# Parallel attention and top-two mixture of experts with layer normalisation

A Trainium2 kernel in raw Bass, and a series of changes to it. Each change is traced through the code, then its result is given.

The kernel walks blocks of 512 tokens, and the expert steps of block `i` (`NCH`, 32 per block) are interleaved with the attention scores of block `i + 1`. TensorE multiplies into eight PSUM banks (`up_ps`, `y_ps`, `s_ps`), VectorE and ScalarE empty them, VectorE does norms, gates and maxima, ScalarE runs the exponentials and Gelu, and GpSimd makes the low halves of `h` and the residuals. SP changes layouts by storing to DRAM scratch tensors such as `q_dram` and `o_dram` and loading them back, so `o_sb` returns as `num` and `den`. Most products are split into high and low parts to keep precision. The order between engines and transfers comes from semaphores; past the setup, their awaited counts grow by a fixed amount per block.

## The inputs

The reference program's inputs, by name, type and shape:

~~~text
L0_attn_x: float32 [32, 256, 128]
L0_attn_Wq: float32 [128, 128]
L0_attn_bq: float32 [128]
L0_attn_Wk: float32 [128, 128]
L0_attn_bk: float32 [128]
L0_attn_Wv: float32 [128, 128]
L0_attn_bv: float32 [128]
L0_attn_Wl: float32 [128, 128]
L0_attn_bl: float32 [128]
L0_attn_Wo: float32 [128, 128]
L0_attn_bo: float32 [128]
L0_ffn_gate_w: float32 [128, 8]
L0_ffn_gate_b: float32 [8]
L0_ffn_w1: float32 [8, 128, 512]
L0_ffn_b1: float32 [8, 512]
L0_ffn_w2: float32 [8, 512, 128]
L0_ffn_b2: float32 [8, 128]
L0_ffn_ln_g: float32 [128]
L0_ffn_ln_b: float32 [128]
~~~

## The kernel

This version passes the check below.

~~~python
from contextlib import ExitStack
import numpy as np
import concourse.bass as bass
from concourse import mybir
from concourse.alu_op_type import AluOpType as ALU
F32 = mybir.dt.float32
F32R = mybir.dt.float32r
ACT = mybir.ActivationFunctionType
AX = mybir.AxisListType
P = 128
D = 128
SEQ = 256
BLK = 512
T = BLK // P
H = 16
HD = D // H
PL = H // 4
E = 8
FF = 512
FC = FF // P
NCH = E * FC
EPS = 1e-5
TEMP = 0.9
SCALE = 1.0 / float(np.sqrt(HD))
RING = 10
HRING = 4
LAG = 8
PSLOTS = 2
UNITS = H
MAX0 = 8
NORM_AT = 4
WO_AT = 8
MT_AT = 28
STAGE = 6
DOWN_AT = (-1, -1, -1, 0, 1, 2, 3, 4)
GT_AT = 1
ACCT_AT = 6
XT_AT = 8
QK_AT = 11
UP0_AT = 13
def build(nc, x, wq, bq, wk, bk, wv, bv, wl, wlp, bl, blp, wo, bo, gate_w, gate_b, w1, b1t, w2, b2t,
          ln_g, ln_b, out):
    NB = x.shape[0] * x.shape[1] // BLK
    x_blk = x.rearrange("(b s) (p u) d -> b p s (u d)", s=2, u=2)
    out_blk = out.rearrange("(b s) (p u) d -> b p s (u d)", s=2, u=2)
    with ExitStack() as ctx:
        def sb(name, shape, dt=F32):
            return ctx.enter_context(nc.sbuf_tensor(name, shape, dt))
        def ps(name, shape):
            return ctx.enter_context(nc.psum_tensor(name, shape, F32))
        def sem(name):
            return ctx.enter_context(nc.semaphore(name))
        q_dram = nc.dram_tensor("q_dram", [4, 32, PL, BLK], F32).ap()
        k_dram = nc.dram_tensor("k_dram", [4, 32, PL, BLK], F32).ap()
        m_dram = nc.dram_tensor("m_dram", [4, PL, BLK], F32).ap()
        g_dram = nc.dram_tensor("g_dram", [E, BLK], F32).ap()
        o_dram = nc.dram_tensor("o_dram", [4, 32, PL, BLK], F32).ap()
        w1_hi, w1_lo = sb("w1_hi", [P, NCH, P], F32R), sb("w1_lo", [P, NCH, P], F32R)
        w2_hi, w2_lo = sb("w2_hi", [P, NCH, P], F32R), sb("w2_lo", [P, NCH, P], F32R)
        wq_hi, wq_lo = sb("wq_hi", [P, D], F32R), sb("wq_lo", [P, D], F32R)
        wk_hi, wk_lo = sb("wk_hi", [P, D], F32R), sb("wk_lo", [P, D], F32R)
        wv_hi, wv_lo = sb("wv_hi", [P, D], F32R), sb("wv_lo", [P, D], F32R)
        gw_hi, gw_lo = sb("gw_hi", [P, E], F32R), sb("gw_lo", [P, E], F32R)
        wo_sb = sb("wo_sb", [P, D])
        cols = sb("cols", [P, 4])
        bv_col = sb("bv_col", [P, 1])
        b1_sb = sb("b1_sb", [P, NCH])
        b2_sb = sb("b2_sb", [P, E])
        gb_bc = sb("gb_bc", [P, E])
        v_bias = sb("v_bias", [P, D])
        res_bias = sb("res_bias", [P, D])
        lng_bc = sb("lng_bc", [P, D])
        ident = sb("ident", [P, P])
        gw_raw = sb("gw_raw", [P, E])
        before = sb("before", [P, E, E])
        pause = sb("pause", [P, 1])
        half = sb("half", [P, T])
        x_sb = sb("x_sb", [P, T, D])
        stats, mv, vare, rstd = sb("stats", [P, T, 6]), sb("mv", [P, T, 2]), sb("vare", [P, T]), sb("rstd", [P, T])
        xn = sb("xn", [P, T, D])
        xT_next = sb("xT_next", [P, 2, BLK], F32R)
        xT = sb("xT", [P, 2, BLK], F32R)
        Qs, Ks = sb("Qs", [P, PL, BLK], F32R), sb("Ks", [P, PL, BLK], F32R)
        V1 = sb("V1", [P, T, H, 2 * HD])
        mx = sb("mx", [P, T, H])
        mT = sb("mT", [H, BLK], F32R)
        prob = sb("prob", [P, PSLOTS, 2, BLK])
        o_sb = sb("o_sb", [P, PL, BLK])
        num, den = sb("num", [P, BLK]), sb("den", [P, BLK])
        xres, base = sb("xres", [P, T, D]), sb("base", [P, T, D])
        z, gexp, gate = sb("z", [P, T, E]), sb("gexp", [P, T, E]), sb("gate", [P, T, E])
        keep, gmax, gsum = sb("keep", [P, T, E]), sb("gmax", [P, T]), sb("gsum", [P, T])
        cmp_a, cmp_b = sb("cmp_a", [P, T, E, E]), sb("cmp_b", [P, T, E, E])
        gT = sb("gT", [E, BLK])
        G = sb("G", [P, E, BLK])
        h = sb("h", [P, HRING, BLK])
        h_hi, h_lo = sb("h_hi", [P, RING, BLK], F32R), sb("h_lo", [P, RING, BLK], F32R)
        q_hl, k_hl = h_hi[:, STAGE:STAGE + 2, :], h_hi[:, STAGE + 2:STAGE + 4, :]
        y_g, accT = sb("y_g", [P, BLK]), sb("accT", [P, BLK])
        stats2, mv2, vare2, rstd2 = sb("stats2", [P, T, 6]), sb("mv2", [P, T, 2]), sb("vare2", [P, T]), sb("rstd2", [P, T])
        fin = sb("fin", [P, T, D])
        up_ps = ps("up_ps", [P, 2, BLK])
        y_ps = ps("y_ps", [P, 2, BLK])
        s_ps = ps("s_ps", [P, 2, 2, BLK])
        a_ps, b_ps = y_ps[:, 0, :], y_ps[:, 1, :]
        mT_ps = s_ps[0:H, 0, 0, :]
        w_in = sem("w_in")
        stage_in = [sem("stage_in0"), sem("stage_in1")]
        stage_used = sem("stage_used")
        small_ready = sem("small_ready")
        const_ready = sem("const_ready")
        dve_const = sem("dve_const")
        w_hi_done = sem("w_hi_done")
        setup_pe = sem("setup_pe")
        x_in = sem("x_in")
        ln1_step = sem("ln1_step")
        rstd_ready = sem("rstd_ready")
        xn_ready = sem("xn_ready")
        xres_ready = sem("xres_ready")
        xT_ps_ready = sem("xT_ps_ready")
        xT_step = sem("xT_step")
        qkvg_ps = sem("qkvg_ps")
        strips_set = sem("strips_set")
        strips_stored = sem("strips_stored")
        qk_split = sem("qk_split")
        v_ready = sem("v_ready")
        z_step = sem("z_step")
        keep_step = sem("keep_step")
        qk_stored = sem("qk_stored")
        qk_loaded = sem("qk_loaded")
        scores_ready = sem("scores_ready")
        max_done = sem("max_done")
        mT_ps_ready = sem("mT_ps_ready")
        mT_ready = sem("mT_ready")
        m_stored = sem("m_stored")
        m_loaded = sem("m_loaded")
        exp_done = sem("exp_done")
        av_done = sem("av_done")
        o_out = sem("o_out")
        o_stored = sem("o_stored")
        o_loaded = sem("o_loaded")
        norm_step = sem("norm_step")
        wo_ps_ready = sem("wo_ps_ready")
        base_ready = sem("base_ready")
        gexp_ready = sem("gexp_ready")
        gate_step = sem("gate_step")
        gT_ps_ready = sem("gT_ps_ready")
        gT_ready = sem("gT_ready")
        g_stored = sem("g_stored")
        g_loaded = sem("g_loaded")
        xT_moved = sem("xT_moved")
        up_done = sem("up_done")
        gelu_done = sem("gelu_done")
        lo_done = sem("lo_done")
        down_done = sem("down_done")
        acc_step = sem("acc_step")
        accT_ps_ready = sem("accT_ps_ready")
        ln2_step = sem("ln2_step")
        rstd2_ready = sem("rstd2_ready")
        fin_step = sem("fin_step")
        out_done = sem("out_done")
        W_SMALL = 16 * 18
        LN1, LN2, ZST, KEEP, GST, NORM = 3, 4, 3, 6, 4, 2
        ACC = 2 * E
        def unit(n):
            return n // 4, n % 2 * 2, n // 2 % 2
        def has_max_unit(n):
            return MAX0 <= n < MAX0 + UNITS
        w1_v = w1.rearrange("e d f -> d e f")
        w2_v = w2.rearrange("e (c p) d -> p (e c) d", p=P)
        halves = [w1_v[:, 0:4, :], w1_v[:, 4:8, :], w2_v[:, 0:16, :], w2_v[:, 16:32, :]]
        block = ctx.enter_context(nc.Block())
        @block.sync
        def _(sp):
            for dst, src in ((cols[:, 0:1], bq), (cols[:, 1:2], bk), (cols[:, 2:3], blp), (bv_col[:, :], bv),
                             (xn[:, 0, :], wq), (xn[:, 1, :], wk), (xn[:, 2, :], wv), (xn[:, 3, :], wl),
                             (xres[:, 0, :], wlp), (wo_sb[:, :], wo), (gw_raw[:, :], gate_w), (b1_sb[:, :], b1t),
                             (b2_sb[:, :], b2t), (gb_bc[:, :], gate_b.partition_broadcast(P)),
                             (xres[:, 1, :], bl.partition_broadcast(P)), (res_bias[:, :], bo.partition_broadcast(P)),
                             (xres[:, 2, :], ln_b.partition_broadcast(P)), (lng_bc[:, :], ln_g.partition_broadcast(P))):
                sp.dma_start(dst, src).then_inc(w_in, 16)
            sp.dma_start(x_sb[:, :, :].rearrange("p (s u) d -> p s (u d)", s=2), x_blk[0]).then_inc(x_in, 16)
            for n in range(2):
                sp.dma_start(G[:, 4 * n:4 * n + 4, :], halves[n]).then_inc(stage_in[n], 16)
            def store_qk():
                for dram, t, src in ((q_dram, q_hl, (0, 0, 1)), (k_dram, k_hl, (0, 1, 0))):
                    for c in range(3):
                        sp.dma_start(dram[:, 8 * c:8 * c + 8, :, :].rearrange("j r g n -> (r g) j n"),
                                     t[:, src[c], :].bitcast(F32)).then_inc(qk_stored, 16)
            def load_qk():
                sp.dma_start(Qs[:, :, :].bitcast(F32), q_dram.rearrange("j r g n -> (j r) g n")).then_inc(qk_loaded, 16)
                sp.dma_start(Ks[:, :, :].bitcast(F32), k_dram.rearrange("j r g n -> (j r) g n")).then_inc(qk_loaded, 16)
            def block_moves(b, x_next, first=False, last=False):
                s = (lambda v: v) if isinstance(b, int) else sp.snap
                w_split, w_qks, w_max = s(b * 4 + 8), s(b * 96 + 192), s(b + 1)
                w_16, w_scores = s(b * 16 + 16), s(b * 2 * UNITS + 2 * UNITS)
                w_olast = s(b * 4 + 4)
                w_acc, w_up, w_xt = s(b * ACC), s(b * NCH), s(b * 2 + 2)
                sp.wait_ge(mT_ready, w_max)
                sp.dma_start(m_dram.rearrange("j g n -> (j g) n"), mT[:, :].bitcast(F32)).then_inc(m_stored, 16)
                sp.wait_ge(m_stored, w_16)
                sp.dma_start(Qs[24:P:32, :, :].bitcast(F32), m_dram).then_inc(m_loaded, 16)
                sp.wait_ge(xn_ready, w_max)
                sp.wait_ge(xres_ready, w_max)
                sp.dma_start(x_sb[:, :, :].rearrange("p (s u) d -> p s (u d)", s=2), x_next).then_inc(x_in, 16)
                if not first:
                    sp.wait_ge(up_done, w_up)
                else:
                    sp.wait_ge(xT_step, w_xt)
                sp.dma_start(xT[:, :, :].bitcast(F32), xT_next[:, :, :].bitcast(F32)).then_inc(xT_moved, 16)
                sp.wait_ge(gT_ready, w_max)
                sp.dma_start(g_dram, gT[:, :]).then_inc(g_stored, 16)
                sp.wait_ge(g_stored, w_16)
                if not first:
                    sp.wait_ge(acc_step, w_acc)
                sp.dma_start(G[:, :, :], g_dram.partition_broadcast(P)).then_inc(g_loaded, 16)
                if not last:
                    sp.wait_ge(qk_split, w_split)
                    store_qk()
                sp.wait_ge(o_out, w_olast)
                sp.dma_start(o_dram.rearrange("j r g n -> (j r) g n"), o_sb[:, :, :]).then_inc(o_stored, 16)
                if not last:
                    sp.wait_ge(qk_stored, w_qks)
                    sp.wait_ge(scores_ready, w_scores)
                    load_qk()
                sp.wait_ge(o_stored, w_16)
                sp.dma_start(num[:, :], o_dram[:, 0:8, :, :].rearrange("j r g n -> (r g) j n")).then_inc(o_loaded, 16)
                sp.dma_start(den[:, :], o_dram[:, 8:16, :, :].rearrange("j r g n -> (r g) j n")).then_inc(o_loaded, 16)
            sp.wait_ge(strips_set, 1)
            sp.dma_start(q_dram.rearrange("j r g n -> (j r) g n"), Ks[:, :, :].bitcast(F32)).then_inc(strips_stored, 16)
            sp.dma_start(k_dram.rearrange("j r g n -> (j r) g n"), Ks[:, :, :].bitcast(F32)).then_inc(strips_stored, 16)
            sp.wait_ge(strips_stored, 32)
            sp.wait_ge(qk_split, 4)
            store_qk()
            sp.wait_ge(qk_stored, 96)
            load_qk()
            block_moves(0, x_blk[1], first=True)
            with sp.Fori(0, NB - 2) as i:
                block_moves(i + 1, x_blk[2:NB][i])
            block_moves(NB - 1, x_blk[NB - 1], last=True)
        @block.gpsimd
        def _(pool):
            nc.gpsimd.memset(ident[:, :], 0.0)
            nc.gpsimd.memset(before[:, :, :], 1.0)
            nc.gpsimd.memset(half[:, :], -0.5).then_inc(const_ready, 1)
            pool.wait_ge(const_ready, 1)
            nc.gpsimd.affine_select(out=ident[:, :], in_=ident[:, :], compare_op=ALU.not_equal, fill=1.0,
                                    base=0, pattern=[[-1, P]], channel_multiplier=1).then_inc(const_ready, 1)
            nc.gpsimd.affine_select(out=before[:, :, :], in_=before[:, :, :], compare_op=ALU.is_gt, fill=0.0,
                                    base=0, pattern=[[1, E], [-1, E]], channel_multiplier=0).then_inc(const_ready, 1)
            pool.wait_ge(const_ready, 3)
            def rstd_of(b):
                pool.wait_ge(ln1_step, b * LN1 + 3)
                nc.gpsimd.tensor_tensor(rstd[:, :], vare[:, :], half[:, :], ALU.pow).then_inc(rstd_ready, 1)
            def residual(b, first):
                if not first:
                    pool.wait_ge(base_ready, b)
                pool.wait_ge(x_in, b * 16 + 16)
                nc.gpsimd.tensor_tensor(xres[:, :, :], x_sb[:, :, :], res_bias[:, :].unsqueeze(1).broadcast_to((P, T, D)),
                                        ALU.add).then_inc(xres_ready, 1)
            def low_part(b, n):
                pool.wait_ge(gelu_done, b * 2 * NCH + 2 * n + 2)
                if n >= RING:
                    pool.wait_ge(down_done, b * NCH + n - RING + 1)
                nc.gpsimd.tensor_tensor(h_lo[:, n % RING, :], h[:, n % HRING, :], h_hi[:, n % RING, :].bitcast(F32),
                                        ALU.subtract).then_inc(lo_done, 1)
            def rstd2_of(b):
                pool.wait_ge(ln2_step, b * LN2 + 3)
                nc.gpsimd.tensor_tensor(rstd2[:, :], vare2[:, :], half[:, :], ALU.pow).then_inc(rstd2_ready, 1)
            def result(b):
                pool.wait_ge(ln2_step, b * LN2 + 4)
                nc.gpsimd.tensor_tensor(fin[:, :, :], fin[:, :, :], lng_bc[:, :].unsqueeze(1).broadcast_to((P, T, D)),
                                        ALU.mult).then_inc(fin_step, 1)
                pool.wait_ge(fin_step, b * 2 + 1)
                nc.gpsimd.tensor_tensor(fin[:, :, :], fin[:, :, :], base[:, :, :], ALU.add).then_inc(fin_step, 1)
            pool.sem_inc(out_done, 16)
            pool.wait_ge(small_ready, 1)
            rstd_of(0)
            residual(0, True)
            rstd_of(1)
            with pool.Fori(0, NB - 1) as i:
                for n in range(NCH):
                    low_part(i, n)
                    if n == WO_AT + 1:
                        residual(i + 1, False)
                rstd_of(i + 2)
                rstd2_of(i)
                result(i)
            for n in range(NCH):
                low_part(NB - 1, n)
            rstd2_of(NB - 1)
            result(NB - 1)
        @block.scalar
        def _(act):
            act.wait_ge(small_ready, 1)
            def gate_exp(b):
                act.wait_ge(z_step, b * ZST + 2)
                nc.scalar.activation(gexp[:, :, :], z[:, :, :], ACT.Exp, scale=1.0 / TEMP).then_inc(gexp_ready, 1)
            def softmax_exp(b, n):
                act.wait_ge(scores_ready, b * 2 * UNITS + UNITS + n + 1)
                if n >= PSLOTS:
                    act.wait_ge(av_done, b * UNITS + n - PSLOTS + 1)
                nc.scalar.activation(prob[:, n % PSLOTS], s_ps[:, n % 2], ACT.Exp, scale=SCALE).then_inc(exp_done, 1)
            def gelu(b, n, stage_free):
                act.wait_ge(up_done, b * NCH + n + 1)
                if n >= HRING:
                    act.wait_ge(lo_done, b * NCH + n - HRING + 1)
                nc.scalar.activation(h[:, n % HRING, :], up_ps[:, n % 2, :], ACT.Gelu, bias=b1_sb[:, n:n + 1]).then_inc(gelu_done, 1)
                if n == STAGE:
                    act.wait_ge(*stage_free)
                if n >= RING:
                    act.wait_ge(down_done, b * NCH + n - RING + 1)
                nc.scalar.activation(h_hi[:, n % RING, :], up_ps[:, n % 2, :], ACT.Gelu, bias=b1_sb[:, n:n + 1]).then_inc(gelu_done, 1)
            def softmax_phase(b):
                gate_exp(b)
                for n in range(UNITS):
                    softmax_exp(b, n)
            def store_out(b):
                act.wait_ge(fin_step, b * 2 + 2)
                act.dma_start(out_blk[b], fin[:, :, :].rearrange("p (s u) d -> p s (u d)", s=2)).then_inc(out_done, 16)
            for n in range(2):
                act.wait_ge(stage_used, n + 1)
                act.dma_start(G[:, 4 * n:4 * n + 4, :].rearrange("p a (b c) -> p (a b) c", c=P),
                              halves[2 + n]).then_inc(stage_in[n], 16)
            softmax_phase(0)
            with act.Fori(0, NB - 1) as i:
                for n in range(NCH):
                    gelu(i, n, (qk_stored, i * 96 + 192))
                softmax_phase(i + 1)
                store_out(i)
            for n in range(NCH):
                gelu(NB - 1, n, (qk_split, NB * 4 + 4))
            store_out(NB - 1)
            act.wait_ge(out_done, 16 * NB + 16)
        @block.vector
        def _(dve):
            def setup():
                count = [0]
                def step(ins):
                    count[0] += 1
                    ins.then_inc(dve_const, 1)
                def stepped():
                    dve.wait_ge(dve_const, count[0])
                nc.vector.memset(Ks[:, :, :].bitcast(F32), -1.0).then_inc(strips_set, 1)
                nc.vector.memset(up_ps[:, :, :], 0.0)
                step(nc.vector.memset(V1[:, :, :, HD:2 * HD], 1.0))
                dve.wait_ge(w_in, W_SMALL)
                step(nc.vector.tensor_copy(base[:, 0, :], bv_col[:, :].broadcast_to((P, D))))
                assert count[0] == 2
                nc.vector.tensor_copy(wq_hi[:, :], xn[:, 0, :])
                step(nc.vector.tensor_copy(gw_hi[:, :], gw_raw[:, :]))
                stepped()
                nc.vector.tensor_tensor(wq_lo[:, :], xn[:, 0, :], wq_hi[:, :].bitcast(F32), ALU.subtract)
                nc.vector.tensor_tensor(gw_lo[:, :], gw_raw[:, :], gw_hi[:, :].bitcast(F32), ALU.subtract)
                nc.vector.tensor_tensor(res_bias[:, :], res_bias[:, :], xres[:, 2, :], ALU.add)
                dve.wait_ge(setup_pe, 1)
                nc.vector.tensor_copy(base[:, 1:3, :], a_ps[:, 0:2 * D].rearrange("p (a b) -> p a b", a=2)).then_inc(dve_const, 1)
                count[0] += 1
                assert count[0] == 4
                dve.wait_ge(setup_pe, 2)
                nc.vector.tensor_copy(wk_hi[:, :], b_ps[:, 0:D])
                step(nc.vector.tensor_copy(wv_hi[:, :], b_ps[:, D:2 * D]))
                stepped()
                nc.vector.tensor_tensor(wk_lo[:, :], b_ps[:, 0:D], wk_hi[:, :].bitcast(F32), ALU.subtract)
                nc.vector.tensor_tensor(wv_lo[:, :], b_ps[:, D:2 * D], wv_hi[:, :].bitcast(F32), ALU.subtract)
                nc.vector.tensor_tensor(v_bias[:, :], b_ps[:, 2 * D:3 * D], xres[:, 1, :], ALU.add)
                nc.vector.tensor_tensor(cols[:, 3:4], b_ps[:, 3 * D:3 * D + 1], cols[:, 2:3], ALU.add).then_inc(small_ready, 1)
                dve.wait_ge(small_ready, 1)
            def split_w(n):
                stage = G[:, 4 * (n % 2):4 * (n % 2) + 4, :].rearrange("p a (b c) -> p (a b) c", c=P)
                hi, lo = ((w1_hi, w1_lo), (w2_hi, w2_lo))[n // 2]
                at = slice(16 * (n % 2), 16 * (n % 2) + 16)
                dve.wait_ge(stage_in[n % 2], 16 * (n // 2) + 16)
                nc.vector.tensor_copy(hi[:, at, :], stage).then_inc(w_hi_done, 1)
                dve.wait_ge(w_hi_done, n + 1)
                nc.vector.tensor_tensor(lo[:, at, :], stage, hi[:, at, :].bitcast(F32), ALU.subtract).then_inc(stage_used, 1)
            def norm_stats(b, src, st, agg, ve, steps, per):
                for t in range(T):
                    last = nc.vector.bn_stats(st[:, t, :], src(t))
                last.then_inc(steps, 1)
                dve.wait_ge(steps, b * per + 1)
                nc.vector.memset(pause[:, :], 0.0)
                for t in range(T):
                    last = nc.vector.bn_aggr(agg[:, t, :], st[:, t, :])
                last.then_inc(steps, 1)
                dve.wait_ge(steps, b * per + 2)
                nc.vector.tensor_scalar(ve[:, :], agg[:, :, 1], EPS, None, ALU.add).then_inc(steps, 1)
            def ln1_stats(b):
                dve.wait_ge(x_in, b * 16 + 16)
                norm_stats(b, lambda t: x_sb[:, t, :], stats, mv, vare, ln1_step, LN1)
            def ln1_apply(b):
                dve.wait_ge(rstd_ready, b + 1)
                for t in range(T):
                    last = nc.vector.tensor_scalar(xn[:, t, :], x_sb[:, t, :], mv[:, t, 0:1], rstd[:, t:t + 1],
                                                   ALU.subtract, ALU.mult)
                last.then_inc(xn_ready, 1)
            def take_xT(b, first):
                dve.wait_ge(xT_ps_ready, b + 1)
                if not first:
                    dve.wait_ge(xT_moved, b * 16)
                nc.vector.tensor_copy(xT_next[:, 0, :], b_ps).then_inc(xT_step, 1)
                dve.wait_ge(xT_step, b * 2 + 1)
                nc.vector.tensor_tensor(xT_next[:, 1, :], b_ps, xT_next[:, 0, :].bitcast(F32),
                                        ALU.subtract).then_inc(xT_step, 1)
            def split_qk(b):
                for m, (ps_, bias, hl) in enumerate(((a_ps, cols[:, 0:1], q_hl), (b_ps, cols[:, 3:4], k_hl))):
                    dve.wait_ge(qkvg_ps, b * 4 + m + 1)
                    nc.vector.tensor_scalar(hl[:, 0, :], ps_, bias, None, ALU.add).then_inc(qk_split, 1)
                    dve.wait_ge(qk_split, b * 4 + 2 * m + 1)
                    nc.vector.scalar_tensor_tensor(hl[:, 1, :], ps_, bias, hl[:, 0, :].bitcast(F32), ALU.add,
                                                   ALU.subtract).then_inc(qk_split, 1)
            def take_v(b, first):
                dve.wait_ge(qkvg_ps, b * 4 + 3)
                nc.vector.tensor_tensor(V1[:, :, :, 0:HD], a_ps.rearrange("p (t h d) -> p t h d", t=T, h=H),
                                        v_bias[:, :].rearrange("p (h d) -> p h d", h=H).unsqueeze(1).broadcast_to((P, T, H, HD)),
                                        ALU.add).then_inc(v_ready, 1)
            def take_logits(b):
                dve.wait_ge(qkvg_ps, b * 4 + 4)
                nc.vector.tensor_tensor(z[:, :, :], b_ps[:, 0:T * E].rearrange("p (t e) -> p t e", t=T),
                                        gb_bc[:, :].unsqueeze(1).broadcast_to((P, T, E)), ALU.add).then_inc(z_step, 1)
                dve.wait_ge(z_step, b * ZST + 1)
                nc.vector.tensor_reduce(gmax[:, :], z[:, :, :], axis=AX.X, op=ALU.max).then_inc(keep_step, 1)
                mine = z[:, :, :].unsqueeze(3).broadcast_to((P, T, E, E))
                other = z[:, :, :].unsqueeze(2).broadcast_to((P, T, E, E))
                nc.vector.tensor_tensor(cmp_a[:, :, :, :], other, mine, ALU.is_equal).then_inc(keep_step, 1)
                nc.vector.tensor_tensor(cmp_b[:, :, :, :], other, mine, ALU.is_gt).then_inc(keep_step, 1)
                dve.wait_ge(keep_step, b * KEEP + 2)
                nc.vector.tensor_tensor(cmp_a[:, :, :, :].rearrange("p t e f -> p t (e f)"),
                                        cmp_a[:, :, :, :].rearrange("p t e f -> p t (e f)"),
                                        before[:, :, :].rearrange("p e f -> p (e f)").unsqueeze(1).broadcast_to((P, T, E * E)),
                                        ALU.mult).then_inc(keep_step, 1)
                dve.wait_ge(keep_step, b * KEEP + 4)
                nc.vector.tensor_tensor(cmp_a[:, :, :, :], cmp_a[:, :, :, :], cmp_b[:, :, :, :], ALU.add).then_inc(keep_step, 1)
                dve.wait_ge(keep_step, b * KEEP + 5)
                nc.vector.tensor_reduce(keep[:, :, :], cmp_a[:, :, :, :], axis=AX.X, op=ALU.add).then_inc(keep_step, 1)
                nc.vector.tensor_tensor(z[:, :, :], z[:, :, :], gmax[:, :].unsqueeze(2).broadcast_to((P, T, E)),
                                        ALU.subtract).then_inc(z_step, 1)
                dve.wait_ge(keep_step, b * KEEP + 6)
                nc.vector.tensor_scalar(keep[:, :, :], keep[:, :, :], 1.5, None, ALU.is_lt).then_inc(z_step, 1)
            def take_max(b, n):
                g, j, s = unit(n)
                dve.wait_ge(scores_ready, b * 2 * UNITS + n + 1)
                heads = slice(4 * j + g, 4 * j + g + 5, 4)
                nc.vector.tensor_reduce(mx[:, 2 * s:2 * s + 2, heads].rearrange("p u j -> p j u"),
                                        s_ps[:, n % 2].rearrange("p j (u k) -> p j u k", u=2),
                                        axis=AX.X, op=ALU.max).then_inc(max_done, 1)
            def take_mT(b, first):
                dve.wait_ge(mT_ps_ready, b + 1)
                if not first:
                    dve.wait_ge(m_stored, b * 16)
                nc.vector.tensor_copy(mT[:, :], mT_ps).then_inc(mT_ready, 1)
            def gates(b):
                dve.wait_ge(gexp_ready, b + 1)
                nc.vector.tensor_tensor(gexp[:, :, :], gexp[:, :, :], keep[:, :, :], ALU.mult).then_inc(gate_step, 1)
                dve.wait_ge(gate_step, b * GST + 1)
                nc.vector.tensor_reduce(gsum[:, :], gexp[:, :, :], axis=AX.X, op=ALU.add).then_inc(gate_step, 1)
                dve.wait_ge(gate_step, b * GST + 2)
                nc.vector.reciprocal(gsum[:, :], gsum[:, :]).then_inc(gate_step, 1)
                dve.wait_ge(gate_step, b * GST + 3)
                nc.vector.tensor_tensor(gate[:, :, :], gexp[:, :, :], gsum[:, :].unsqueeze(2).broadcast_to((P, T, E)),
                                        ALU.mult).then_inc(gate_step, 1)
            def take_gT(b, first):
                dve.wait_ge(gT_ps_ready, b + 1)
                if not first:
                    dve.wait_ge(g_stored, b * 16)
                nc.vector.tensor_copy(gT[:, :], up_ps[0:E, 1, :]).then_inc(gT_ready, 1)
            def take_o(b, g, first):
                dve.wait_ge(av_done, b * UNITS + 4 * g + 4)
                if g == 0 and not first:
                    dve.wait_ge(o_stored, b * 16)
                nc.vector.tensor_copy(o_sb[:, g, :], up_ps[:, g % 2, :]).then_inc(o_out, 1)
            def attn_norm(b):
                dve.wait_ge(o_loaded, b * 32 + 32)
                nc.vector.reciprocal(den[:, :], den[:, :]).then_inc(norm_step, 1)
                dve.wait_ge(norm_step, b * NORM + 1)
                nc.vector.tensor_tensor(num[:, :], num[:, :], den[:, :], ALU.mult).then_inc(norm_step, 1)
            def attn_add(b):
                dve.wait_ge(wo_ps_ready, b + 1)
                dve.wait_ge(xres_ready, b + 1)
                dve.wait_ge(lo_done, b * NCH + 1)
                nc.vector.tensor_tensor(base[:, :, :], b_ps.rearrange("p (t d) -> p t d", t=T), xres[:, :, :],
                                        ALU.add).then_inc(base_ready, 1)
            def gate_y(b, e):
                if e == 0:
                    dve.wait_ge(g_loaded, b * 16 + 16)
                dve.wait_ge(down_done, b * NCH + FC * (e + 1))
                if e >= 2:
                    dve.wait_ge(acc_step, b * ACC + 2 * e - 1)
                dst = accT[:, :] if e == 0 else y_g[:, :]
                nc.vector.scalar_tensor_tensor(dst, y_ps[:, e % 2, :], b2_sb[:, e:e + 1], G[:, e, :], ALU.add, ALU.mult).then_inc(acc_step, 1)
            def add_y(b, e):
                if e == 0:
                    return
                dve.wait_ge(acc_step, b * ACC + 2 * e)
                nc.vector.tensor_tensor(accT[:, :], accT[:, :], y_g[:, :], ALU.add).then_inc(acc_step, 2 if e == E - 1 else 1)
            def ln2_stats(b):
                dve.wait_ge(accT_ps_ready, b + 1)
                norm_stats(b, lambda t: a_ps[:, t * D:(t + 1) * D], stats2, mv2, vare2, ln2_step, LN2)
            def ln2_apply(b):
                dve.wait_ge(rstd2_ready, b + 1)
                dve.wait_ge(out_done, b * 16 + 16)
                for t in range(T):
                    last = nc.vector.tensor_scalar(fin[:, t, :], a_ps[:, t * D:(t + 1) * D], mv2[:, t, 0:1],
                                                   rstd2[:, t:t + 1], ALU.subtract, ALU.mult)
                last.then_inc(ln2_step, 1)
            setup()
            ln1_stats(0)
            ln1_apply(0)
            take_xT(0, True)
            split_qk(0)
            take_v(0, True)
            take_logits(0)
            for n in range(4):
                split_w(n)
            for n in range(UNITS):
                take_max(0, n)
            take_mT(0, True)
            gates(0)
            take_gT(0, True)
            ln1_stats(1)
            ln1_apply(1)
            take_o(0, 0, True)
            take_o(0, 1, True)
            take_xT(1, False)
            take_o(0, 2, True)
            split_qk(1)
            take_o(0, 3, True)
            with dve.Fori(0, NB - 1) as i:
                for n in range(NCH):
                    if n == 1:
                        take_v(i + 1, False)
                        take_logits(i + 1)
                    if n == NORM_AT:
                        attn_norm(i)
                    if n == WO_AT:
                        attn_add(i)
                    if n > LAG and (n - LAG) % FC == 0:
                        gate_y(i, (n - LAG) // FC - 1)
                    if has_max_unit(n):
                        take_max(i + 1, n - MAX0)
                    if n > LAG and (n - LAG) % FC == 0:
                        add_y(i, (n - LAG) // FC - 1)
                    if n == MT_AT:
                        take_mT(i + 1, False)
                gate_y(i, E - 3)
                add_y(i, E - 3)
                gates(i + 1)
                gate_y(i, E - 2)
                add_y(i, E - 2)
                take_gT(i + 1, False)
                ln1_stats(i + 2)
                take_o(i + 1, 0, False)
                gate_y(i, E - 1)
                add_y(i, E - 1)
                ln1_apply(i + 2)
                ln2_stats(i)
                take_o(i + 1, 1, False)
                ln2_apply(i)
                take_xT(i + 2, False)
                take_o(i + 1, 2, False)
                split_qk(i + 2)
                take_o(i + 1, 3, False)
            last_b = NB - 1
            attn_norm(last_b)
            attn_add(last_b)
            for e in range(E):
                gate_y(last_b, e)
                add_y(last_b, e)
            ln2_stats(last_b)
            ln2_apply(last_b)
        @block.tensor
        def _(pe):
            def split_product(dst, w_hi, w_lo, m_hi, m_lo, first=True, last=True):
                nc.tensor.matmul(dst, w_hi, m_hi, start=first, stop=False)
                nc.tensor.matmul(dst, w_lo, m_hi, start=False, stop=False)
                return nc.tensor.matmul(dst, w_hi, m_lo, start=False, stop=last)
            def setup():
                pe.wait_ge(const_ready, 3)
                pe.wait_ge(w_in, W_SMALL)
                nc.tensor.transpose(a_ps[:, 0:D], xn[:, 1, :], ident[:, :])
                nc.tensor.transpose(a_ps[:, D:2 * D], xn[:, 2, :], ident[:, :]).then_inc(setup_pe, 1)
                pe.wait_ge(dve_const, 4)
                nc.tensor.matmul(b_ps[:, 0:D], base[:, 1, :], xres[:, 0, :], start=True, stop=True)
                nc.tensor.matmul(b_ps[:, D:2 * D], base[:, 2, :], xn[:, 3, :], start=True, stop=True)
                nc.tensor.matmul(b_ps[:, 2 * D:3 * D], base[:, 0, :], xn[:, 3, :], start=True, stop=True)
                nc.tensor.matmul(b_ps[:, 3 * D:3 * D + 1], xres[:, 0, :], cols[:, 1:2], start=True, stop=True).then_inc(setup_pe, 1)
                pe.wait_ge(small_ready, 1)
            def make_xT(b, b_ps_used=None):
                if b_ps_used is not None:
                    pe.wait_ge(*b_ps_used)
                pe.wait_ge(xn_ready, b + 1)
                for t in range(T):
                    last = nc.tensor.transpose(b_ps[:, t * P:(t + 1) * P], xn[:, t, :], ident[:, :])
                last.then_inc(xT_ps_ready, 1)
            def make_qk(b, a_ps_used=None):
                pe.wait_ge(xT_step, b * 2 + 2)
                if a_ps_used is not None:
                    pe.wait_ge(*a_ps_used)
                split_product(a_ps, wq_hi[:, :], wq_lo[:, :], xT_next[:, 0, :], xT_next[:, 1, :]).then_inc(qkvg_ps, 1)
                split_product(b_ps, wk_hi[:, :], wk_lo[:, :], xT_next[:, 0, :], xT_next[:, 1, :]).then_inc(qkvg_ps, 1)
            def make_v_logits(b):
                pe.wait_ge(qk_split, b * 4 + 2)
                for t in range(T):
                    tok = slice(t * P, (t + 1) * P)
                    last = split_product(a_ps[:, tok], xT_next[:, 0, tok], xT_next[:, 1, tok], wv_hi[:, :], wv_lo[:, :])
                last.then_inc(qkvg_ps, 1)
                pe.wait_ge(qk_split, b * 4 + 4)
                for t in range(T):
                    tok = slice(t * P, (t + 1) * P)
                    last = split_product(b_ps[:, t * E:(t + 1) * E], xT_next[:, 0, tok], xT_next[:, 1, tok], gw_hi[:, :], gw_lo[:, :])
                last.then_inc(qkvg_ps, 1)
            def max_scores(b, n):
                g, j, s = unit(n)
                if n == 0:
                    pe.wait_ge(qk_loaded, b * 32 + 32)
                if n >= 2:
                    pe.wait_ge(max_done, b * UNITS + n - 1)
                for u in range(2):
                    for d in range(2):
                        rows = slice(32 * (j + d), 32 * (j + d) + 24)
                        last = nc.tensor.matmul(s_ps[:, n % 2, d, u * SEQ:(u + 1) * SEQ],
                                                Qs[rows, g, s * SEQ + u * P:s * SEQ + (u + 1) * P],
                                                Ks[rows, g, s * SEQ:(s + 1) * SEQ], start=True, stop=True)
                last.then_inc(scores_ready, 1)
            def make_mT(b):
                pe.wait_ge(max_done, b * UNITS + UNITS)
                for t in range(T):
                    last = nc.tensor.transpose(mT_ps[:, t * P:(t + 1) * P], mx[:, t, :], ident[:, :])
                last.then_inc(mT_ps_ready, 1)
            def soft_scores(b, n):
                g, j, s = unit(n)
                if n == 0:
                    pe.wait_ge(m_loaded, b * 16 + 16)
                if n >= 2:
                    pe.wait_ge(exp_done, b * UNITS + n - 1)
                for u in range(2):
                    for d in range(2):
                        rows = slice(32 * (j + d), 32 * (j + d) + 25)
                        last = nc.tensor.matmul(s_ps[:, n % 2, d, u * SEQ:(u + 1) * SEQ],
                                                Ks[rows, g, s * SEQ + u * P:s * SEQ + (u + 1) * P],
                                                Qs[rows, g, s * SEQ:(s + 1) * SEQ], start=True, stop=True)
                last.then_inc(scores_ready, 1)
            def weigh(b, n):
                g, j, s = unit(n)
                if n == 4:
                    pe.wait_ge(gT_ready, b + 1)
                if n % 4 == 0 and g >= 2:
                    pe.wait_ge(o_out, b * PL + g - 1)
                pe.wait_ge(exp_done, b * UNITS + n + 1)
                for u in range(2):
                    for d in range(2):
                        rows = slice(32 * (j + d), 32 * (j + d) + 2 * HD)
                        last = nc.tensor.matmul(up_ps[rows, g % 2, s * SEQ:(s + 1) * SEQ], V1[:, 2 * s + u, 4 * (j + d) + g, :],
                                                prob[:, n % PSLOTS, d, u * SEQ:(u + 1) * SEQ], start=u == 0, stop=u == 1)
                last.then_inc(av_done, 1)
            def make_gT(b):
                pe.wait_ge(gate_step, b * GST + 4)
                for t in range(T):
                    last = nc.tensor.transpose(up_ps[0:E, 1, t * P:(t + 1) * P], gate[:, t, :], ident[:, :])
                last.then_inc(gT_ps_ready, 1)
            def attn_out(b, b_ps_used):
                pe.wait_ge(norm_step, b * NORM + 2)
                pe.wait_ge(*b_ps_used)
                for t in range(T):
                    last = nc.tensor.matmul(b_ps[:, t * D:(t + 1) * D], num[:, t * P:(t + 1) * P], wo_sb[:, :],
                                            start=True, stop=True)
                last.then_inc(wo_ps_ready, 1)
            def up(b, n):
                if n == 0:
                    pe.wait_ge(xT_moved, b * 16 + 16)
                if n < 2:
                    pe.wait_ge(o_out, b * PL + PL - 1 + n)
                else:
                    pe.wait_ge(gelu_done, b * 2 * NCH + 2 * n - 2)
                split_product(up_ps[:, n % 2, :], w1_hi[:, n, :], w1_lo[:, n, :], xT[:, 0, :], xT[:, 1, :]).then_inc(up_done, 1)
            def down(b, n, a_ps_used=None):
                e, c = n // FC, n % FC
                pe.wait_ge(lo_done, b * NCH + n + 1)
                if n == 0:
                    pe.wait_ge(*a_ps_used)
                if c == 0 and e == 1:
                    pe.wait_ge(base_ready, b + 1)
                if c == 0 and e >= 2:
                    pe.wait_ge(acc_step, b * ACC + max(1, 2 * (e - 2)))
                split_product(y_ps[:, e % 2, :], w2_hi[:, n, :], w2_lo[:, n, :], h_hi[:, n % RING, :], h_lo[:, n % RING, :],
                              first=c == 0, last=c == FC - 1).then_inc(down_done, 1)
            def make_accT(b):
                pe.wait_ge(acc_step, b * ACC + ACC)
                for t in range(T):
                    last = nc.tensor.transpose(a_ps[:, t * D:(t + 1) * D], accT[:, t * P:(t + 1) * P], ident[:, :])
                last.then_inc(accT_ps_ready, 1)
            def softmax_phase(b, former=None):
                def deferred(n):
                    for m, at in enumerate(DOWN_AT):
                        if at == n and former is not None:
                            down(former, NCH - LAG + m)
                deferred(-1)
                soft_scores(b, 0)
                soft_scores(b, 1)
                for n in range(UNITS):
                    if n + 2 < UNITS:
                        soft_scores(b, n + 2)
                    weigh(b, n)
                    if n == GT_AT:
                        make_gT(b)
                    deferred(n)
                    if former is not None and n == ACCT_AT:
                        make_accT(former)
                    if n == XT_AT:
                        make_xT(b + 1, (z_step, 1) if former is None else None)
                    if n == QK_AT:
                        make_qk(b + 1, (v_ready, 1) if former is None else (ln2_step, former * LN2 + LN2))
                    if n == UP0_AT:
                        if former is None:
                            pe.wait_ge(stage_used, 4)
                        up(b, 0)
            setup()
            make_xT(0)
            make_qk(0)
            make_v_logits(0)
            for n in range(UNITS):
                max_scores(0, n)
            make_mT(0)
            softmax_phase(0)
            with pe.Fori(0, NB - 1) as i:
                for n in range(NCH):
                    if n > 0:
                        up(i, n)
                    if n == 1:
                        make_v_logits(i + 1)
                    if has_max_unit(n):
                        max_scores(i + 1, n - MAX0)
                    if n >= LAG:
                        down(i, n - LAG, (v_ready, i + 2))
                    if n == WO_AT:
                        attn_out(i, (z_step, i * ZST + ZST + 1))
                    if n == MT_AT:
                        make_mT(i + 1)
                softmax_phase(i + 1, i)
            for n in range(NCH):
                if n > 0:
                    up(NB - 1, n)
                if n == WO_AT:
                    attn_out(NB - 1, (qk_split, NB * 4 + 4))
                if n >= LAG:
                    down(NB - 1, n - LAG, (qk_split, NB * 4 + 2))
            for n in range(NCH - LAG, NCH):
                down(NB - 1, n)
            make_accT(NB - 1)
def kernel(**inputs):
    import concourse.bacc as _bacc
    from concourse import mybir as _mybir
    from concourse.bass_utils import run_bass_kernel_spmd as _run
    a = {n: np.ascontiguousarray(v) for n, v in inputs.items()}
    chan = np.arange(D).reshape(4, PL, HD).transpose(2, 1, 0).reshape(-1)
    laid = {
        "x": a["L0_attn_x"],
        "wq": a["L0_attn_Wq"][:, chan], "bq": a["L0_attn_bq"][chan].reshape(D, 1),
        "wk": a["L0_attn_Wk"], "bk": a["L0_attn_bk"].reshape(D, 1),
        "wv": a["L0_attn_Wv"], "bv": a["L0_attn_bv"].reshape(D, 1),
        "wl": a["L0_attn_Wl"], "wlp": a["L0_attn_Wl"][:, chan],
        "bl": a["L0_attn_bl"], "blp": a["L0_attn_bl"][chan].reshape(D, 1),
        "wo": a["L0_attn_Wo"][chan, :], "bo": a["L0_attn_bo"],
        "gate_w": a["L0_ffn_gate_w"], "gate_b": a["L0_ffn_gate_b"],
        "w1": a["L0_ffn_w1"], "b1t": a["L0_ffn_b1"].reshape(NCH, P).T,
        "w2": a["L0_ffn_w2"], "b2t": a["L0_ffn_b2"].T,
        "ln_g": a["L0_ffn_ln_g"], "ln_b": a["L0_ffn_ln_b"],
    }
    nc = _bacc.Bacc("TRN2", target_bir_lowering=False, num_devices=1)
    arrays, args = {}, []
    for name, v in laid.items():
        v = np.ascontiguousarray(v)
        arrays["in_" + name] = v
        args.append(nc.dram_tensor("in_" + name, v.shape, _mybir.dt.from_np(v.dtype), kind="ExternalInput").ap())
    out = nc.dram_tensor("out", a["L0_attn_x"].shape, _mybir.dt.float32, kind="ExternalOutput").ap()
    build(nc, *args, out)
    r = _run(nc, [arrays], core_ids=[0])
    return r.results[0]["out"]
~~~

## The check

Each version is built for the chip and then run in the instruction-level simulator with its race detector on. The run must end, and the outputs must be finite and agree with the reference within bounds. A version can fail by a data race (a PSUM bank conflict among them), a semaphore race, a deadlock, NaN or inf, wrong values, a read of memory that it has not written, or a refusal by the build. The simulator fills memory that was never written with NaN and refuses most reads of bytes that still belong to an earlier tile.

## Change 1, to the kernel above

~~~diff
--- before.py
+++ after.py
@@ -27,9 +27,9 @@
 LAG = 8
 PSLOTS = 2
 UNITS = H
-MAX0 = 8
-NORM_AT = 4
-WO_AT = 8
+MAX0 = 9
+NORM_AT = 6
+WO_AT = 9
 MT_AT = 28
 STAGE = 6
 DOWN_AT = (-1, -1, -1, 0, 1, 2, 3, 4)
@@ -188,13 +188,17 @@
                         sp.dma_start(dram[:, 8 * c:8 * c + 8, :, :].rearrange("j r g n -> (r g) j n"),
                                      t[:, src[c], :].bitcast(F32)).then_inc(qk_stored, 16)
             def load_qk():
-                sp.dma_start(Qs[:, :, :].bitcast(F32), q_dram.rearrange("j r g n -> (j r) g n")).then_inc(qk_loaded, 16)
-                sp.dma_start(Ks[:, :, :].bitcast(F32), k_dram.rearrange("j r g n -> (j r) g n")).then_inc(qk_loaded, 16)
+                for planes in (slice(0, PL // 2), slice(PL // 2, PL)):
+                    for strips, dram in ((Qs, q_dram), (Ks, k_dram)):
+                        sp.dma_start(strips[:, planes, :].bitcast(F32),
+                                     dram[:, :, planes, :].rearrange("j r g n -> (j r) g n")).then_inc(qk_loaded, 16)
+            def store_o(planes):
+                sp.dma_start(o_dram[:, :, planes, :].rearrange("j r g n -> (j r) g n"), o_sb[:, planes, :]).then_inc(o_stored, 16)
             def block_moves(b, x_next, first=False, last=False):
                 s = (lambda v: v) if isinstance(b, int) else sp.snap
                 w_split, w_qks, w_max = s(b * 4 + 8), s(b * 96 + 192), s(b + 1)
                 w_16, w_scores = s(b * 16 + 16), s(b * 2 * UNITS + 2 * UNITS)
-                w_olast = s(b * 4 + 4)
+                w_ohalf, w_olast, w_o2 = s(b * 4 + 2), s(b * 4 + 4), s(b * 32 + 32)
                 w_acc, w_up, w_xt = s(b * ACC), s(b * NCH), s(b * 2 + 2)
                 sp.wait_ge(mT_ready, w_max)
                 sp.dma_start(m_dram.rearrange("j g n -> (j g) n"), mT[:, :].bitcast(F32)).then_inc(m_stored, 16)
@@ -214,18 +218,20 @@
                 if not first:
                     sp.wait_ge(acc_step, w_acc)
                 sp.dma_start(G[:, :, :], g_dram.partition_broadcast(P)).then_inc(g_loaded, 16)
+                sp.wait_ge(o_out, w_ohalf)
+                store_o(slice(0, PL // 2))
                 if not last:
                     sp.wait_ge(qk_split, w_split)
                     store_qk()
                 sp.wait_ge(o_out, w_olast)
-                sp.dma_start(o_dram.rearrange("j r g n -> (j r) g n"), o_sb[:, :, :]).then_inc(o_stored, 16)
+                store_o(slice(PL // 2, PL))
+                sp.wait_ge(o_stored, w_o2)
+                sp.dma_start(num[:, :], o_dram[:, 0:8, :, :].rearrange("j r g n -> (r g) j n")).then_inc(o_loaded, 16)
+                sp.dma_start(den[:, :], o_dram[:, 8:16, :, :].rearrange("j r g n -> (r g) j n")).then_inc(o_loaded, 16)
                 if not last:
                     sp.wait_ge(qk_stored, w_qks)
                     sp.wait_ge(scores_ready, w_scores)
                     load_qk()
-                sp.wait_ge(o_stored, w_16)
-                sp.dma_start(num[:, :], o_dram[:, 0:8, :, :].rearrange("j r g n -> (r g) j n")).then_inc(o_loaded, 16)
-                sp.dma_start(den[:, :], o_dram[:, 8:16, :, :].rearrange("j r g n -> (r g) j n")).then_inc(o_loaded, 16)
             sp.wait_ge(strips_set, 1)
             sp.dma_start(q_dram.rearrange("j r g n -> (j r) g n"), Ks[:, :, :].bitcast(F32)).then_inc(strips_stored, 16)
             sp.dma_start(k_dram.rearrange("j r g n -> (j r) g n"), Ks[:, :, :].bitcast(F32)).then_inc(strips_stored, 16)
@@ -467,7 +473,7 @@
             def take_o(b, g, first):
                 dve.wait_ge(av_done, b * UNITS + 4 * g + 4)
                 if g == 0 and not first:
-                    dve.wait_ge(o_stored, b * 16)
+                    dve.wait_ge(o_stored, b * 32)
                 nc.vector.tensor_copy(o_sb[:, g, :], up_ps[:, g % 2, :]).then_inc(o_out, 1)
             def attn_norm(b):
                 dve.wait_ge(o_loaded, b * 32 + 32)
@@ -612,7 +618,9 @@
             def max_scores(b, n):
                 g, j, s = unit(n)
                 if n == 0:
-                    pe.wait_ge(qk_loaded, b * 32 + 32)
+                    pe.wait_ge(qk_loaded, b * 64 + 32)
+                if n == UNITS // 2:
+                    pe.wait_ge(qk_loaded, b * 64 + 64)
                 if n >= 2:
                     pe.wait_ge(max_done, b * UNITS + n - 1)
                 for u in range(2):
~~~

The change splits the strip loads and the `o_sb` store into plane halves, moves the `num` and `den` loads ahead of `load_qk`, and shifts `MAX0`, `NORM_AT` and `WO_AT` later. Two things are to be checked: whether `qk_loaded` at `b * 64 + 32` implies that both first-half loads have landed, and whether `o_stored` at `w_o2` covers both stores before `o_dram` is read.

`load_qk` issues four transfers with no wait between them: `Qs` and `Ks` planes 0–1, then `Qs` and `Ks` planes 2–3. Each adds 16 to the single `qk_loaded`. In block 0 `max_scores` passes at 32 and reads planes 0 and 1 for units 0 to 7.

The Trainium skill, page "DMA: Bandwidth & Descriptors", states that the 16 is counted by engines that finish independently, and that a later transfer in flight can fill the count awaited for an earlier one. Eight engines done with all four transfers give 8 × 4 = 32 while the other eight have delivered nothing. The wait at `n == 0` can thus pass on increments of the second-half loads, with parts of planes 0–1 still old. It does not imply the first half; this is a semaphore race.

`o_stored` rises by 16 + 16 per block, and `w_o2` is `b * 32 + 32`. The next block's stores stand behind that wait, so only both complete stores reach it. That place holds.

Verdict: it fails with a semaphore race.

Result: the version failed with a semaphore race.

~~~text
SemaphoreRace: PE (I-1747) waits for semaphore $124 qk_loaded >= 32, which can be met by SP (I-85) (incremented it to 16), SP (I-86) (incremented it to 32) and also by SP (I-87) (incremented it to 48), SP (I-88) (incremented it to 64): on hardware the wait may pass after either.
~~~

## Change 2, to the kernel above

~~~diff
--- before.py
+++ after.py
@@ -127,7 +127,7 @@
         z_step = sem("z_step")
         keep_step = sem("keep_step")
         qk_stored = sem("qk_stored")
-        qk_loaded = sem("qk_loaded")
+        qk_loaded = [sem("qk_loaded0"), sem("qk_loaded1")]
         scores_ready = sem("scores_ready")
         max_done = sem("max_done")
         mT_ps_ready = sem("mT_ps_ready")
@@ -188,13 +188,17 @@
                         sp.dma_start(dram[:, 8 * c:8 * c + 8, :, :].rearrange("j r g n -> (r g) j n"),
                                      t[:, src[c], :].bitcast(F32)).then_inc(qk_stored, 16)
             def load_qk():
-                sp.dma_start(Qs[:, :, :].bitcast(F32), q_dram.rearrange("j r g n -> (j r) g n")).then_inc(qk_loaded, 16)
-                sp.dma_start(Ks[:, :, :].bitcast(F32), k_dram.rearrange("j r g n -> (j r) g n")).then_inc(qk_loaded, 16)
+                for side, planes in enumerate((slice(0, PL // 2), slice(PL // 2, PL))):
+                    for strips, dram in ((Qs, q_dram), (Ks, k_dram)):
+                        sp.dma_start(strips[:, planes, :].bitcast(F32),
+                                     dram[:, :, planes, :].rearrange("j r g n -> (j r) g n")).then_inc(qk_loaded[side], 16)
+            def store_o(planes):
+                sp.dma_start(o_dram[:, :, planes, :].rearrange("j r g n -> (j r) g n"), o_sb[:, planes, :]).then_inc(o_stored, 16)
             def block_moves(b, x_next, first=False, last=False):
                 s = (lambda v: v) if isinstance(b, int) else sp.snap
                 w_split, w_qks, w_max = s(b * 4 + 8), s(b * 96 + 192), s(b + 1)
                 w_16, w_scores = s(b * 16 + 16), s(b * 2 * UNITS + 2 * UNITS)
-                w_olast = s(b * 4 + 4)
+                w_ohalf, w_olast, w_o2 = s(b * 4 + 2), s(b * 4 + 4), s(b * 32 + 32)
                 w_acc, w_up, w_xt = s(b * ACC), s(b * NCH), s(b * 2 + 2)
                 sp.wait_ge(mT_ready, w_max)
                 sp.dma_start(m_dram.rearrange("j g n -> (j g) n"), mT[:, :].bitcast(F32)).then_inc(m_stored, 16)
@@ -214,18 +218,20 @@
                 if not first:
                     sp.wait_ge(acc_step, w_acc)
                 sp.dma_start(G[:, :, :], g_dram.partition_broadcast(P)).then_inc(g_loaded, 16)
+                sp.wait_ge(o_out, w_ohalf)
+                store_o(slice(0, PL // 2))
                 if not last:
                     sp.wait_ge(qk_split, w_split)
                     store_qk()
                 sp.wait_ge(o_out, w_olast)
-                sp.dma_start(o_dram.rearrange("j r g n -> (j r) g n"), o_sb[:, :, :]).then_inc(o_stored, 16)
+                store_o(slice(PL // 2, PL))
+                sp.wait_ge(o_stored, w_o2)
+                sp.dma_start(num[:, :], o_dram[:, 0:8, :, :].rearrange("j r g n -> (r g) j n")).then_inc(o_loaded, 16)
+                sp.dma_start(den[:, :], o_dram[:, 8:16, :, :].rearrange("j r g n -> (r g) j n")).then_inc(o_loaded, 16)
                 if not last:
                     sp.wait_ge(qk_stored, w_qks)
                     sp.wait_ge(scores_ready, w_scores)
                     load_qk()
-                sp.wait_ge(o_stored, w_16)
-                sp.dma_start(num[:, :], o_dram[:, 0:8, :, :].rearrange("j r g n -> (r g) j n")).then_inc(o_loaded, 16)
-                sp.dma_start(den[:, :], o_dram[:, 8:16, :, :].rearrange("j r g n -> (r g) j n")).then_inc(o_loaded, 16)
             sp.wait_ge(strips_set, 1)
             sp.dma_start(q_dram.rearrange("j r g n -> (j r) g n"), Ks[:, :, :].bitcast(F32)).then_inc(strips_stored, 16)
             sp.dma_start(k_dram.rearrange("j r g n -> (j r) g n"), Ks[:, :, :].bitcast(F32)).then_inc(strips_stored, 16)
@@ -467,7 +473,7 @@
             def take_o(b, g, first):
                 dve.wait_ge(av_done, b * UNITS + 4 * g + 4)
                 if g == 0 and not first:
-                    dve.wait_ge(o_stored, b * 16)
+                    dve.wait_ge(o_stored, b * 32)
                 nc.vector.tensor_copy(o_sb[:, g, :], up_ps[:, g % 2, :]).then_inc(o_out, 1)
             def attn_norm(b):
                 dve.wait_ge(o_loaded, b * 32 + 32)
@@ -612,7 +618,9 @@
             def max_scores(b, n):
                 g, j, s = unit(n)
                 if n == 0:
-                    pe.wait_ge(qk_loaded, b * 32 + 32)
+                    pe.wait_ge(qk_loaded[0], b * 32 + 32)
+                if n == UNITS // 2:
+                    pe.wait_ge(qk_loaded[1], b * 32 + 32)
                 if n >= 2:
                     pe.wait_ge(max_done, b * UNITS + n - 1)
                 for u in range(2):
~~~

The change splits the strip loads and the `o_sb` store into plane halves, gives each load half its own `qk_loaded` semaphore, and moves the `num` and `den` loads ahead of `load_qk`. Two things are to be checked: whether every plane `max_scores` reads is covered by the `qk_loaded` entry already waited on, and whether `o_stored` at `w_o2` implies that both `store_o` transfers have landed.

`unit(n)` gives plane `g = n // 4`: units 0 to 7 read planes 0–1, units 8 to 15 planes 2–3. Side 0 of `load_qk` fills planes 0–1 of `Qs` and `Ks` and adds 32 to `qk_loaded[0]`; side 1 does so for planes 2–3 and `qk_loaded[1]`. `max_scores` awaits `b * 32 + 32` on entry 0 at unit 0 and on entry 1 at unit 8. The next block's loads stand behind `scores_ready` at `w_scores`, all 32 score units, so no later load can fill either count. Every plane is covered.

Two `store_o` calls add 16 each, and `w_o2` is `b * 32 + 32`, with no further store issued before it. The Trainium skill, page "DMA: Bandwidth & Descriptors", states that the full count means the data has landed, so `num` and `den` read complete planes.

The moved loads still follow `w_olast`. `take_o(b, 3)` comes after `attn_add` of the former block on DVE, whose `wo_ps_ready` wait shows that PE has finished with the old `num`.

Verdict: it passes the check.

Result: the version passed the check.

## Change 3, on top of change 2

~~~diff
--- before.py
+++ after.py
@@ -27,9 +27,9 @@
 LAG = 8
 PSLOTS = 2
 UNITS = H
-MAX0 = 8
-NORM_AT = 4
-WO_AT = 8
+MAX0 = 9
+NORM_AT = 6
+WO_AT = 9
 MT_AT = 28
 STAGE = 6
 DOWN_AT = (-1, -1, -1, 0, 1, 2, 3, 4)
@@ -473,7 +473,7 @@
             def take_o(b, g, first):
                 dve.wait_ge(av_done, b * UNITS + 4 * g + 4)
                 if g == 0 and not first:
-                    dve.wait_ge(o_stored, b * 32)
+                    dve.wait_ge(o_stored, b * 16)
                 nc.vector.tensor_copy(o_sb[:, g, :], up_ps[:, g % 2, :]).then_inc(o_out, 1)
             def attn_norm(b):
                 dve.wait_ge(o_loaded, b * 32 + 32)
~~~

The change moves `MAX0`, `NORM_AT` and `WO_AT` later and sets the `o_stored` wait in `take_o` to `b * 16`. Two things are to be checked: whether both `store_o` transfers of the former block have finished reading `o_sb` before `take_o` overwrites it, and whether the waits among `attn_out`, `attn_add`, `residual` and `down` can all be met in the new order.

Each block adds 16 + 16 to `o_stored`, so `b * 16` asks for only 16 of 32 when `b` is 1. On DVE, however, `take_o(i + 1, 0, False)` stands after `attn_norm(i)`, which awaits `o_loaded` at `i * 32 + 32`. SP issues the `num` and `den` loads behind that count only after `sp.wait_ge(o_stored, w_o2)`, which is also `i * 32 + 32`. DVE therefore reaches `take_o` with both stores complete, and the weaker wait is already met.

PE reaches `attn_out` at step 9. It needs `norm_step` from DVE step 6 and `z_step` from DVE step 1; up to there PE needs only four low parts, through `gelu` 7. `attn_add` at DVE step 9 needs `attn_out`, the earlier `xres_ready` and one `lo_done`. Pool waits for `base_ready` in `residual` after `low_part` 10, beyond all of these. `take_max` unit 0 follows `attn_add`, and PE needs its `max_done` first at step 11. `down` for expert 1 comes at step 12. No circle forms.

Verdict: it passes the check.

Result: the version passed the check.

## Change 4, on top of change 3

~~~diff
--- before.py
+++ after.py
@@ -224,8 +224,8 @@
                     sp.wait_ge(qk_split, w_split)
                     store_qk()
                 sp.wait_ge(o_out, w_olast)
-                store_o(slice(PL // 2, PL))
-                sp.wait_ge(o_stored, w_o2)
+                sp.dma_start(o_dram.rearrange("j r g n -> (j r) g n"), o_sb[:, :, :]).then_inc(o_stored, 16)
+                sp.wait_ge(o_stored, w_16)
                 sp.dma_start(num[:, :], o_dram[:, 0:8, :, :].rearrange("j r g n -> (r g) j n")).then_inc(o_loaded, 16)
                 sp.dma_start(den[:, :], o_dram[:, 8:16, :, :].rearrange("j r g n -> (r g) j n")).then_inc(o_loaded, 16)
                 if not last:
@@ -473,7 +473,7 @@
             def take_o(b, g, first):
                 dve.wait_ge(av_done, b * UNITS + 4 * g + 4)
                 if g == 0 and not first:
-                    dve.wait_ge(o_stored, b * 16)
+                    dve.wait_ge(o_stored, b * 32)
                 nc.vector.tensor_copy(o_sb[:, g, :], up_ps[:, g % 2, :]).then_inc(o_out, 1)
             def attn_norm(b):
                 dve.wait_ge(o_loaded, b * 32 + 32)
~~~

The change replaces the second-half `store_o` by a store of all of `o_sb`, waits for `o_stored` at `w_16` after it, and sets the wait in `take_o` to `b * 32`. Two things are to be checked: whether `o_stored` at `w_16` implies that all of `o_dram` has landed before `num` and `den` load, and whether the two stores' writes to shared `o_dram` planes are ordered.

Each block now raises `o_stored` by 16 for the store of planes 0–1 and by 16 for the store of all planes. `w_16` is `b * 16 + 16`, so block 0 asks for 16, which the first store alone can supply. `num` and `den` may then read planes 2 and 3 while the full store is in flight. That wait does not imply a complete `o_dram`, but it stands after the full store in SP's program, so the next fault is met first.

`store_o(slice(0, PL // 2))` writes planes 0–1 of `o_dram`, and the full store writes them again. Between the two, SP waits only for `qk_split` and `o_out`, never for `o_stored`. The Trainium skill, page "DMA: Bandwidth & Descriptors", states that a later data descriptor may finish its write before an earlier one, even on one ring. The two writes of `o_dram` are unordered, a data race in block 0. Both carry the same `o_sb` bytes, so this overlap alone would not harm a chip; the short `w_16` wait could.

Verdict: it fails with a data race.

Result: the version failed with a data race.

~~~text
RaceCondition: Single-core race (core 0)
WRITE(o_dram) without proper synchronization with prior op WRITE(o_dram) that updates o_stored to 16, but this WRITE only waited on o_stored >= 0. Both are SDMA packets (numbered per (queue, engine) ring, over the whole run, in the order their producers registered them): prior is packets on HWDGE queue of SP (qSPDynamicHW) engines 0,1,2,3,4,5,6,7,8,9,10,11,12,13,14,15 (#39 on engine 0); current is packets on HWDGE queue of SP (qSPDynamicHW) engines 0,1,2,3,4,5,6,7,8,9,10,11,12,13,14,15 (#46 on engine 0): same ring (engine 0), but no packet from #39 up to (not including) #46 carries DMB or WB,  [cut]
[cut]
~~~

## Change 5, on top of change 2

~~~diff
--- before.py
+++ after.py
@@ -27,8 +27,8 @@
 LAG = 8
 PSLOTS = 2
 UNITS = H
-MAX0 = 8
-NORM_AT = 4
+MAX0 = 9
+NORM_AT = 5
 WO_AT = 8
 MT_AT = 28
 STAGE = 6
@@ -218,8 +218,6 @@
                 if not first:
                     sp.wait_ge(acc_step, w_acc)
                 sp.dma_start(G[:, :, :], g_dram.partition_broadcast(P)).then_inc(g_loaded, 16)
-                sp.wait_ge(o_out, w_ohalf)
-                store_o(slice(0, PL // 2))
                 if not last:
                     sp.wait_ge(qk_split, w_split)
                     store_qk()
~~~

The change sets `MAX0` to 9 and `NORM_AT` to 5, and removes the `w_ohalf` wait and the first-half `store_o` from `block_moves`. Two things are to be checked: whether the max units, shifted by one step, still finish before `make_mT`, and whether the remaining stores fill all of `o_dram` and bring `o_stored` to `w_o2`.

With `MAX0 = 9` the sixteen units run at steps 9 to 24 on PE and DVE, each `max_scores` from unit 2 on waiting for `take_max` of the unit two earlier. `make_mT` and `take_mT` stand at step 28, and `attn_norm` at step 5 precedes `attn_out` at step 8. These positions hold.

One store per block remains, `store_o(slice(PL // 2, PL))`, which adds 16 to `o_stored`. In block 0 SP waits for `w_o2` = 32. The next increment is SP's own store in the following `block_moves`, behind this wait. `num` and `den` are therefore never loaded, and `o_loaded` stays 0 against the 32 that DVE awaits in `attn_norm(0)`. `norm_step` stays 0, so PE stops in `attn_out` at step 8 after nine `up` calls. ACT's `gelu` 9 needs a tenth `up_done`, and Pool's `low_part` 9 needs that `gelu`. No engine can raise `o_stored`: a deadlock. Planes 0–1 of `o_dram` also go unwritten, but the loads that would read them are never reached.

Verdict: it deadlocks.

Result: the version deadlocked.

~~~text
DeadlockException: Deadlock detected!
simulate(): machine quiescent with 7 timeline(s) still parked — deadlock:
  Core 0: SP waits for an instruction of its own.
  The program has branches, so an instruction said to be still to come may never run.
  Core 0: SP is stuck at I-112 (DMACopy, kernel.py:227): o_stored (Sem135) is 16 and must be >= 32. SP I-169 (DMACopy, kernel.py:196) would add 16, but comes 29 instructions after this wait, on the same engine; 1 more instruction would add to it.
  Core 0: PE is stuck at I-3119 (FusedRegOps, just before kernel.py:671): norm_step (Sem137) is 0 and must be >= 2. DVE I-1339 (Reciprocal, kernel.py:478) would add 1, but DVE is stuck at it; 3 more instructions would add to it.
[cut]
~~~

## Change 6, on top of change 2

~~~diff
--- before.py
+++ after.py
@@ -27,8 +27,8 @@
 LAG = 8
 PSLOTS = 2
 UNITS = H
-MAX0 = 8
-NORM_AT = 4
+MAX0 = 10
+NORM_AT = 5
 WO_AT = 8
 MT_AT = 28
 STAGE = 6
~~~

The change starts the max units at `MAX0 = 10` and runs `attn_norm` one step later, at `NORM_AT = 5`. Two things are to be checked: whether `max_scores` and `take_max` can advance against `max_done` and `scores_ready` and finish before `MT_AT`, and whether `attn_norm` completes `num` before `attn_out` at `WO_AT` reads it, with no circular wait.

With `MAX0 = 10` the units occupy steps 10 to 25 on both engines. `max_scores` unit `u` uses slot `u % 2` of `s_ps` and, from unit 2 on, waits for `take_max` unit `u - 2`; `take_max` unit `u` waits for `max_scores` unit `u`. PE at step `n` thus needs DVE's step `n - 2`, and DVE at step `n` needs PE's step `n`, so both advance. Step 25 lies before `MT_AT = 28`, where `make_mT` awaits all 16 maxima.

`attn_norm` at DVE step 5 raises `norm_step` twice, once for the reciprocal of `den` and once for the product in `num`. `attn_out` at PE step 8 awaits `i * NORM + 2`, so it reads `num` only after the product. `attn_norm` itself awaits `o_loaded`, whose loads depend on `o_stored` and on `o_out` counts raised before this pass of the loop. Earlier on DVE, `take_v` and `take_logits` at step 1 need PE's step 1 only. Nothing on PE's side up to step 8 is owed to a later DVE step, so no circle exists.

Verdict: it passes the check.

Result: the version passed the check.

## Change 7, on top of change 6

~~~diff
--- before.py
+++ after.py
@@ -28,8 +28,8 @@
 PSLOTS = 2
 UNITS = H
 MAX0 = 10
-NORM_AT = 5
-WO_AT = 8
+NORM_AT = 6
+WO_AT = 9
 MT_AT = 28
 STAGE = 6
 DOWN_AT = (-1, -1, -1, 0, 1, 2, 3, 4)
@@ -218,8 +218,6 @@
                 if not first:
                     sp.wait_ge(acc_step, w_acc)
                 sp.dma_start(G[:, :, :], g_dram.partition_broadcast(P)).then_inc(g_loaded, 16)
-                sp.wait_ge(o_out, w_ohalf)
-                store_o(slice(0, PL // 2))
                 if not last:
                     sp.wait_ge(qk_split, w_split)
                     store_qk()
~~~

The change sets `NORM_AT` to 6 and `WO_AT` to 9, and removes the `w_ohalf` wait and the first-half `store_o` from `block_moves`. Two things are to be checked: whether the stores left in each block raise `o_stored` to `w_o2` and write every `o_dram` plane that `num` and `den` read, and whether `attn_add` raises `base_ready` before `down` for expert 1 needs it.

One store per block is left, `store_o(slice(PL // 2, PL))`, for planes 2–3; it adds 16 to `o_stored`. SP then waits for `w_o2`, which is `b * 32 + 32`. In block 0 the count is 16 against 32, and the next increment would come from SP's own store in the following `block_moves`, behind this wait. SP stops before loading `num` and `den`, so `o_loaded` stays 0.

DVE blocks in `attn_norm(0)` at step 6, needing 32 of `o_loaded`. PE blocks in `attn_out` at step 9, needing 2 of `norm_step`, which stays 0. Ten `up` calls have been made, so ACT's `gelu` 10 lacks an eleventh `up_done`, and Pool's `low_part` 10 lacks that `gelu`. None of them raises `o_stored`, so the circle is closed.

`attn_add` at step 9 stands before `down` for expert 1 at step 12, which is the right order, but neither is reached. Planes 0–1 of `o_dram` also go unwritten; the loads that would read them stand behind the blocked wait.

Verdict: it deadlocks.

Result: the version deadlocked.

~~~text
DeadlockException: Deadlock detected!
simulate(): machine quiescent with 6 timeline(s) still parked — deadlock:
  Core 0: SP waits for an instruction of its own.
  The program has branches, so an instruction said to be still to come may never run.
  Core 0: SP is stuck at I-112 (DMACopy, kernel.py:227): o_stored (Sem135) is 16 and must be >= 32. SP I-169 (DMACopy, kernel.py:196) would add 16, but comes 29 instructions after this wait, on the same engine; 1 more instruction would add to it.
  Core 0: PE is stuck at I-3119 (FusedRegOps, just before kernel.py:671): norm_step (Sem137) is 0 and must be >= 2. DVE I-1339 (Reciprocal, kernel.py:478) would add 1, but DVE is stuck at it; 3 more instructions would add to it.
[cut]
~~~
